# A change to a kernel

A Trainium2 kernel in raw Bass. Each change is traced through the code before it is run; then its result is given, and at the end why.

## The inputs

From the reference program:

~~~python
kernel_name = 'mk_lm_tower_d1_tok_ids512_r4_9d927a'
~~~

The reference program's inputs, by name, type and shape:

~~~text
x: int32 [2, 2048]
L0_tok_weight: float32 [64, 128]
L0_tok_end_ids: int32 [2]
L0_attn_Wq: float32 [8, 16]
L0_attn_Wk: float32 [8, 16]
L0_attn_Wv: float32 [8, 16, 16]
L0_attn_Wm: float32 [128, 128]
L0_ffn_ln_g: float32 [128]
L0_ffn_ln_b: float32 [128]
L0_ffn_w_r: float32 [8, 128]
L0_ffn_b_r: float32 [8]
L0_ffn_W1: float32 [8, 128, 512]
L0_ffn_b1: float32 [8, 512]
L0_ffn_W2: float32 [8, 512, 128]
L0_ffn_b2: float32 [8, 128]
~~~

## The kernel

This version passes the check below. Parts that the changes do not touch are left out, as marked.

~~~python
from contextlib import ExitStack
import numpy as np
import concourse.bass as bass
from concourse import mybir
F32 = mybir.dt.float32
F32R = mybir.dt.float32r
BF16 = mybir.dt.bfloat16
I32 = mybir.dt.int32
ALU = mybir.AluOpType
ACT = mybir.ActivationFunctionType
AX = mybir.AxisListType
P = 128
B, T, D = 2, 2048, 128
SYM = 64
STATES = 3
CLS = STATES * SYM
ROWS = B * CLS
NT = ROWS // P
H, HD = 8, 16
HA = HD + 1
VB = 2 * HA
LOW = 32
KR = LOW + B * H
Q_HI, Q_LO = 2 * LOW, 3 * LOW
E, DH = 8, 512
FT = DH // P
J = T // P
EPS = 1e-5
HALF = 64
PAIRS = H // 2
ABSENT = 1e18
BANK = 512
UNITS = NT * PAIRS
GR = LOW + E
HT = 2 * B
def build(nc, x, weight, end_ids, columns, wv, wm, b_r, w1, ffn_columns, w2, out):
    ctx = ExitStack()
    with ctx:
        def sb(name, shape, dt=F32):
            return ctx.enter_context(nc.sbuf_tensor(name, shape, dt))
        def sem(name):
            return ctx.enter_context(nc.semaphore(name))
        ps = ctx.enter_context(nc.psum_tensor("ps", [P, 8, BANK], F32))
# ... lines 44 to 59 left out
        ident = sb("ident", [P, P])
# ... lines 61 to 64 left out
        iota_part = sb("iota_part", [P, 1])
# ... lines 66 to 72 left out
        before = sb("before", [P, E, E])
        neg_half = sb("neg_half", [P, NT])
        warm = sb("warm", [P, 1])
        warm2 = sb("warm2", [P, 1])
# ... lines 77 to 95 left out
        cls_dram = nc.dram_tensor("cls_dram", [1, B * J * P], BF16).ap()
# ... lines 97 to 106 left out
        h0 = sb("h0", [P, NT, D])
        u_h0 = sb("u_h0", [P, NT, D])
        kq_cols = sb("kq_cols", [P, 4, LOW])
        keys_hl = sb("keys_hl", [P, STATES, SYM], F32R)
        key_side = sb("key_side", [P, STATES, H, SYM], F32R)
        query_side = sb("query_side", [P, ROWS], F32R)
        count = sb("count", [P, B * STATES])
        v_rows = sb("v_rows", [P, STATES * D])
        count_half = sb("count_half", [P, B * STATES, 2])
        v_cnt = sb("v_cnt", [P, STATES, PAIRS, P])
        base_scale = sb("base_scale", [P, NT])
        base_shift = sb("base_shift", [P, NT])
        prob = sb("prob", [P, PAIRS, STATES, ROWS])
        prob_flat = prob[:].rearrange("p k s q -> p (k s q)")
        iota_sym = (prob_flat[:, 0:SYM * B * J // 2].bitcast(BF16)
                    .rearrange("p (c t) -> p c t", c=SYM))
        hot_sym = (prob_flat[:, SYM * B * J // 2:SYM * B * J].bitcast(BF16)
                   .rearrange("p (c t) -> p c t", c=SYM))
        closest = sb("closest", [P, NT, H])
# ... lines 126 to 130 left out
        h1 = sb("h1", [P, NT, D])
        stats3 = sb("stats3", [P, NT, 6])
        mv3 = sb("mv3", [P, NT, 2])
        var3 = sb("var3", [P, NT, 2])
        rstd3 = sb("rstd3", [P, NT, 2])
        hn = sb("hn", [P, NT, D])
        hn_t = sb("hn_t", [P, ROWS])
        hn_hi = sb("hn_hi", [P, ROWS], F32R)
        hn_lo = sb("hn_lo", [P, ROWS], F32R)
        logit = sb("logit", [P, NT, E])
        above = sb("above", [P, NT, E, E])
        tie = xn[:].rearrange("p k d -> p (k d)")[:, 0:NT * E * E].rearrange("p (t o e) -> p t o e", t=NT, o=E)
        rank = sb("rank", [P, NT, E])
        top = sb("top", [P, NT, 1])
        shifted = sb("shifted", [P, NT, E])
        e_exp = sb("e_exp", [P, NT, E])
        chosen = sb("chosen", [P, NT, E])
        gsum = sb("gsum", [P, NT, 1])
        grec = sb("grec", [P, NT, 1])
        gate = sb("gate", [P, NT, P])
        gates_hl = sb("gates_hl", [P, ROWS], F32R)
        term = sb("term", [P, 2, ROWS])
        acc = sb("acc", [P, ROWS])
        gate_bc = sb("gate_bc", [P, 2, ROWS])
        tab = sb("tab", [P, NT, 2, D], F32R)
        w1_flat = w1_f[:].rearrange("p e f -> p (e f)")
        hid = w1_flat[:, 0:2 * FT * ROWS].rearrange("p (k t r) -> p k t r", k=2, t=FT)
        base = w1_flat[:, 2 * FT * ROWS:2 * FT * ROWS + ROWS].rearrange("p (t d) -> p t d", t=NT)
# ... lines 159 to 186 left out
        xnt_ready = sem("xnt_ready")
        twice_ready = sem("twice_ready")
        kq_zero = sem("kq_zero")
        kq_ready = sem("kq_ready")
        row_masks = sem("row_masks")
        query_zero = sem("query_zero")
        batch_rows = sem("batch_rows")
        queryrow_done = sem("queryrow_done")
        query_split = sem("query_split")
        value_zero = sem("value_zero")
        xb_ready = sem("xb_ready")
        moments_done = sem("moments_done")
        side_ready = sem("side_ready")
        last_side = sem("last_side")
        direct_done = sem("direct_done")
        closest_ready = sem("closest_ready")
        turned_done = sem("turned_done")
        square_ready = sem("square_ready")
        near_ready = sem("near_ready")
# ... lines 206 to 225 left out
        o_done = sem("o_done")
        base_coef = sem("base_coef")
        u_ready = sem("u_ready")
        headst_done = sem("headst_done")
        headst_ready = sem("headst_ready")
        heads_ready = sem("heads_ready")
        att_done = sem("att_done")
        att_read = sem("att_read")
        h1_ready = sem("h1_ready")
        base_ready = sem("base_ready")
        baset_done = sem("baset_done")
        baset_ready = sem("baset_ready")
        hn_ready = sem("hn_ready")
        hnt_done = sem("hnt_done")
        hnt_ready = sem("hnt_ready")
        hn_split = sem("hn_split")
        logit_done = sem("logit_done")
        logit_read = sem("logit_read")
        shifted_ready = sem("shifted_ready")
        gexp_ready = sem("gexp_ready")
        gate_zero = sem("gate_zero")
        gate_ready = sem("gate_ready")
        gatet_done = sem("gatet_done")
        gate_split = sem("gate_split")
        w1_hi_ready = sem("w1_hi_ready")
        w1_lo_ready = sem("w1_lo_ready")
        up_done = sem("up_done")
        gelu_ready = sem("gelu_ready")
        down_done = sem("down_done")
# ... lines 255 to 270 left out
        BK_QUERY, BK_KEY = 4, 3
        DIRECT_BANKS = (0, 1)
        TURNED_BANKS = (2, 4, 5)
        NEAR_BANKS = (3, 2, 1)
        O_BANKS = (7, 6)
        CHAIN_BANKS = (3, 0, 3)
        ROUTE_BANKS = (4, 5, 4)
        TILE_COLS = (slice(0, P), slice(P, 2 * P), slice(HALF, HALF + P))
        HOT_RUN = J // 2
        HOT_STEPS = HT * J // HOT_RUN
        Y_GROUPS = B * J // 2
        OUTPUTS = [(0, 1), (1, 1)] + [(g, 2) for g in range(2, Y_GROUPS - 2, 2)] + [(Y_GROUPS - 2, 1), (Y_GROUPS - 1, 1)]
        SMALL = 3
        def heads_parts(i):
            return (1, 3, 4)[i]
        def tile(i):
            return slice(i * P, (i + 1) * P)
        def att_bank(i):
            return CHAIN_BANKS[i]
        def direct_bank(n):
            return ps[:, DIRECT_BANKS[n % 2], 0:CLS * 2]
        def turned_bank(n):
            return ps[:, TURNED_BANKS[n % 3], 0:ROWS]
# ... lines 294 to 317 left out
        def _(pool):
            n = 0
            def step(ins):
                nonlocal n
                n += 1
                ins.then_inc(pool_step, 1)
            def settle():
                pool.wait_ge(pool_step, n)
            G = nc.gpsimd
# ... lines 327 to 372 left out
            G.memset(keys_hl[Q_LO:Q_LO + H].bitcast(F32), -1.0).then_inc(key_zero, 1)
            pool.wait_ge(key_zero, 2)
            G.memset(gate[:], 0.0).then_inc(gate_zero, 1)
            pool.wait_ge(var_ready, 1)
            G.tensor_tensor(rstd[:, 1, 0:2], var[:, 1, 0:2], neg_half[:, 0:2], ALU.pow).then_inc(rstd_ready, 1)
            def low_w1(e):
                pool.wait_ge(w1_hi_ready, e + 1)
                G.tensor_tensor(w1_lo[:, e], w1_f[:, e], w1_hi[:, e].bitcast(F32), ALU.subtract).then_inc(w1_lo_ready, 1)
            def roots(i):
                for k in (1, 0):
                    pool.wait_ge(var3_ready, 2 * i + 2 - k)
                    G.tensor_tensor(rstd3[:, i, k:k + 1], var3[:, i, k:k + 1], neg_half[:, 0:1],
                                    ALU.pow).then_inc(rstd3_ready, 1)
            pool.wait_ge(var_ready, 2)
            G.tensor_tensor(rstd[:, 0], var[:, 0], neg_half[:], ALU.pow).then_inc(rstd_ready, 1)
            def weigh_counts():
                pool.wait_ge(values_copied, 2)
                pool.wait_ge(row_masks, 2)
                step(G.tensor_tensor(count_half[:], count[:].unsqueeze(2)
                                     .to_broadcast([P, B * STATES, 2]), half_of_row[:].unsqueeze(1)
                                     .to_broadcast([P, B * STATES, 2]), ALU.mult))
                settle()
                pool.wait_ge(value_zero, 1)
                for b in range(B):
                    G.tensor_copy(v_cnt[:, :, :, b * VB:(b + 1) * VB].rearrange("p s k (m e) -> p s k m e", m=2)[..., HD],
                                  count_half[:, b * STATES:(b + 1) * STATES].unsqueeze(2)
                                  .to_broadcast([P, STATES, PAIRS, 2])).then_inc(v_ready, 1)
            def weigh_values(b):
                heads_of = [P, PAIRS, 2, HD]
                for st in range(STATES):
                    G.tensor_tensor(v_cnt[:, st, :, b * VB:(b + 1) * VB].rearrange("p k (m e) -> p k m e", m=2)[..., 0:HD],
                                    v_rows[:, st * D:(st + 1) * D].rearrange("p (k m e) -> p k m e", k=PAIRS, m=2),
                                    count_half[:, b * STATES + st].unsqueeze(1).unsqueeze(3).to_broadcast(heads_of),
                                    ALU.mult).then_inc(v_ready, 1)
            weigh_counts()
            weigh_values(0)
            weigh_values(1)
            pool.wait_ge(side_ready, PAIRS - 1)
            pool.wait_ge(last_side, 2)
            for e in range(E):
                low_w1(e)
            for i in range(NT):
                roots(i)
            def sum_up(e):
                pool.wait_ge(term_ready, e + 1)
                if e == 0:
                    pool.wait_ge(baset_ready, 1)
                else:
                    pool.wait_ge(acc_ready, e)
                G.tensor_tensor(acc[:], acc[:], term[:, e % 2], ALU.add).then_inc(acc_ready, 1)
            for e in range(E - 2):
                sum_up(e)
        @block.scalar
        def _(act):
            act.dma_start(ends_i[:], end_ids.to_broadcast([P, 2])).then_inc(end_in, 16)
            act.dma_start(cols[:], columns).then_inc(cols_in, 16)
            for dst, src in ((wm_sb[:], wm), (br_row[:], b_r.to_broadcast([P, E])), (ffn_cols[:], ffn_columns)):
                act.dma_start(dst, src).then_inc(small_in, 16)
            act.wait_ge(ident_ready, 2)
            nc.scalar.activation(warm[:], iota_part[:], ACT.Exp, scale=-1.0)
            act.wait_ge(query_zero, 1)
            act.wait_ge(row_masks, 1)
            nc.scalar.activation(query_side[0:KR].rearrange("p (b q) -> p b q", b=B),
                                 batch_of_row[0:KR].unsqueeze(2).to_broadcast([KR, B, CLS]), ACT.Copy).then_inc(batch_rows, 1)
            act.wait_ge(xf_ready, 1)
            nc.scalar.activation(x_b[:], x_f[:].rearrange("p b j -> p (b j)"), ACT.Copy).then_inc(xb_ready, 1)
            nc.scalar.activation(v_cnt[:, :, :, B * VB:P].rearrange("p s k n -> p (s k) n"),
                                 ident[:, 0:P - B * VB].unsqueeze(1).to_broadcast([P, STATES * PAIRS, P - B * VB]),
                                 ACT.Copy, scale=0.0).then_inc(value_zero, 1)
            for n, (a, z) in enumerate(((0, 2), (2, 3))):
                act.wait_ge(h0_done, n + 1)
                nc.scalar.activation(h0[:, a:z], ps[:, BK_H0, a * D:z * D].rearrange("p (t d) -> p t d", d=D),
                                     ACT.Copy).then_inc(h0_ready, 1)
            def high_w1(e):
                act.wait_ge(w1_in[e // 2], 16)
                nc.scalar.activation(w1_hi[:, e], w1_f[:, e], ACT.Copy).then_inc(w1_hi_ready, 1)
            def squares(n):
                k, st = n // STATES, n % STATES
                act.wait_ge(turned_done, n + 1)
                nc.scalar.activation(prob[:, k, st], turned_bank(n), ACT.Square, scale=0.5).then_inc(square_ready, 1)
            def spread_near(i):
                act.wait_ge(closest_ready, PAIRS * (i + 1))
                nc.scalar.activation(near[:, i], closest[:, i].unsqueeze(2).to_broadcast([P, H, SYM]), ACT.Square,
                                     scale=0.5).then_inc(near_ready, 1)
            def exps(i, k):
                act.wait_ge(shift_ready, i * PAIRS + k + 1)
                p = prob[:, k, :, tile(i)]
                nc.scalar.activation(p, p, ACT.Exp, scale=-1.0).then_inc(prob_ready, 1)
            def turn_heads(i):
                act.wait_ge(headst_done, i + 1)
                nc.scalar.activation(heads_t[:, i], ps[:, att_bank(i), 2 * P:3 * P], ACT.Copy).then_inc(headst_ready, 1)
            def take_residual(i):
                act.wait_ge(att_done, i + 1)
                nc.scalar.activation(h1[:, i], ps[:, att_bank(i), 3 * P:4 * P], ACT.Copy).then_inc(h1_ready, 1)
            def take_rows(i):
                act.wait_ge(hnt_done, i + 1)
                nc.scalar.activation(hn_t[:, tile(i)], ps[:, ROUTE_BANKS[i], 0:P], ACT.Identity, scale=g_col,
                                     bias=b_col).then_inc(hnt_ready, 1)
            for e in range(E):
                high_w1(e)
            def residual_base(i):
                if i == 0:
                    act.wait_ge(base_coef, 1)
                nc.scalar.activation(u_h0[:, i], h0[:, i], ACT.Identity, scale=base_scale[:, i:i + 1],
                                     bias=base_shift[:, i:i + 1]).then_inc(u_ready, 1)
            for i in range(NT):
                residual_base(i)
            act.wait_ge(clsrow_done, 1)
            nc.scalar.activation(cls_row[:], ps[0:B * J, BK_CNT, 384:512], ACT.Copy).then_inc(clsrow_ready, 1)
            act.wait_ge(keyrow_done, 1)
            nc.scalar.activation(query_side[Q_HI:Q_LO + H].rearrange("p (b q) -> p b q", b=B),
                                 ps[Q_HI:Q_LO + H, BK_KEY, 0:CLS].unsqueeze(1).to_broadcast([Q_LO + H - Q_HI, B, CLS]),
                                 ACT.Copy).then_inc(query_split, 1)
            def spread_keys(h):
                act.wait_ge(key_split, 2)
                nc.scalar.activation(key_side[:, :, h], keys_hl[:].bitcast(F32), ACT.Copy,
                                     scale=head_of_row[:, h:h + 1]).then_inc(last_side, 1)
            spread_keys(H - 2)
            spread_keys(H - 1)
# ... lines 492 to 494 left out
            act.wait_ge(count_done, 1)
            nc.scalar.activation(count[:], ps[:, BK_CNT, 256:256 + B * STATES], ACT.Copy).then_inc(values_copied, 1)
            act.wait_ge(v_done, 1)
            nc.scalar.activation(v_rows[:], ps[:, BK_QV, 0:STATES * D], ACT.Copy).then_inc(values_copied, 1)
            for n in range(2, 5):
                squares(n)
# ... lines 501 to 507 left out
            exps(0, 3)
            spread_near(2)
            for k in range(PAIRS):
                exps(1, k)
            exps(2, 0)
            exps(2, 1)
            turn_heads(0)
            exps(2, 2)
            exps(2, 3)
            take_residual(0)
            turn_heads(1)
            take_rows(0)
            take_residual(1)
            turn_heads(2)
            take_rows(1)
            take_residual(2)
            take_rows(2)
            act.wait_ge(shifted_ready, 1)
            nc.scalar.activation(e_exp[:], shifted[:], ACT.Exp).then_inc(gexp_ready, 1)
            nc.scalar.activation(warm2[:], iota_part[:], ACT.Gelu)
            act.wait_ge(small_in, 16 * SMALL)
            def take_gates(e):
                act.wait_ge(gateb_done, e + 1)
                if e >= 2:
                    act.wait_ge(term_ready, e - 1)
                nc.scalar.activation(gate_bc[:, e % 2], ps[:, 6, 0:ROWS], ACT.Copy).then_inc(gateb_ready, 1)
            for e in range(E):
                for f in range(FT):
                    n = e * FT + f
                    act.wait_ge(up_done, n + 1)
                    if e >= 2:
                        act.wait_ge(down_done, n - 2 * FT + 1)
                    nc.scalar.activation(hid[:, e % 2, f], ps[:, n % 4, 0:ROWS], ACT.Gelu,
                                         bias=b1_col[:, e, f:f + 1]).then_inc(gelu_ready, 1)
                    if e == 2 and f == 0:
                        act.wait_ge(baset_done, 1)
                        nc.scalar.activation(acc[:], ps[:, 6, 0:ROWS], ACT.Copy).then_inc(baset_ready, 1)
                    if e >= 2 and f == (2 if e == 2 else 1):
                        take_gates(e - 2)
            take_gates(E - 2)
            take_gates(E - 1)
            for g in range(Y_GROUPS):
                act.wait_ge(y_done, g + 1)
                nc.scalar.activation(y[:, g * 2 // J, g * 2 % J:g * 2 % J + 2],
                                     ps[:, (g + NT) % 8, :].rearrange("p (j k d) -> p j k d", j=2, k=2)[:, :, 0],
                                     ACT.Copy).then_inc(y_hi, 1)
        @block.vector
        def _(dve):
            n = 0
            def step(ins):
                nonlocal n
                n += 1
                ins.then_inc(dve_step, 1)
            def settle():
                dve.wait_ge(dve_step, n)
            V = nc.vector
# ... lines 564 to 570 left out
            V.tensor_reduce(batch_of_row[:], ident[:].rearrange("p (j b h) -> p b j h", b=B, h=H), AX.XY,
                            ALU.add).then_inc(row_masks, 1)
            settle()
            for s, k in ((1, 1), (2, 0)):
# ... lines 575 to 580 left out
            V.tensor_tensor(gather[:], ident[0:SYM, 0:SYM].unsqueeze(1).to_broadcast(blocks),
                            end_hot[:].unsqueeze(2).to_broadcast(blocks), ALU.add).then_inc(gather_ready, 1)
            dve.wait_ge(xf_ready, 1)
            step(V.tensor_scalar(code0[:], x_f[:], ends_f[:, 0:1], 2.0, ALU.is_equal, ALU.mult))
# ... lines 585 to 590 left out
            for b in range(B):
                V.tensor_tensor_scan(local[:, b, ::-1], no_end[:, b, ::-1], code[:, b, ::-1], 0.0,
                                     ALU.mult, ALU.add).then_inc(total_ready, 1)
            def hot_symbols(b):
                half = slice(b * J, (b + 1) * J)
                V.tensor_tensor(hot_sym[:, :, half], x_b[:, half].unsqueeze(1).to_broadcast([P, SYM, J]),
                                iota_sym[:, :, half], ALU.is_equal).then_inc(hot_ready, 1)
            dve.wait_ge(xb_ready, 1)
            hot_symbols(0)
            dve.wait_ge(total_done, 1)
            step(V.tensor_copy(total_row[:], ps[0:B, BK_CNT, 0:P]))
            settle()
            step(V.tensor_scalar(total_none[:], total_row[:], 0.0, None, ALU.is_equal))
            settle()
            V.tensor_tensor_scan(carry_row[:, 0:P][:, ::-1], total_none[:, ::-1], total_row[:, ::-1], 0.0,
                                 ALU.mult, ALU.add).then_inc(carry_ready, 1)
            def moments(src, i, st, m):
                step(V.bn_stats(st[:, i], src))
                settle()
                step(V.bn_aggr(m[:, i], st[:, i]))
                settle()
            dve.wait_ge(h0_ready, 1)
            for i in range(2):
                V.bn_stats(stats[:, i], h0[:, i]).then_inc(moments_done, 1)
            dve.wait_ge(carry_done, 1)
            step(V.tensor_copy(carry[:], ps[:, BK_XNT, 2 * P:2 * P + B]))
            settle()
            for b in range(B):
                step(V.tensor_tensor_scan(final[:, b, ::-1], no_end[:, b, ::-1], code[:, b, ::-1],
                                          carry[:, b:b + 1], ALU.mult, ALU.add))
# ... lines 621 to 625 left out
            settle()
            V.tensor_scalar(var[:, 1, 0:2], mv[:, 0:2, 1], 1.0 + EPS, EPS * EPS, ALU.mult, ALU.add).then_inc(var_ready, 1)
            dve.wait_ge(iota_ready, 2)
            codes = [P, J, B, STATES]
# ... lines 630 to 633 left out
            for i in range(2):
                V.tensor_scalar(xn[:, i], h0[:, i], mv[:, i, 0:1], rstd[:, 1, i:i + 1], ALU.subtract,
                                ALU.mult).then_inc(xn_ready, 1)
            dve.wait_ge(cols_in, 16)
            dve.wait_ge(mask_ready, 1)
            dve.wait_ge(kq_zero, 1)
            V.tensor_scalar(kq_cols[:, 0:2, 0:B * H].rearrange("p g (b h) -> p g b h", b=B),
                            head_mask[:].unsqueeze(1).unsqueeze(1).to_broadcast([P, 2, B, H]), wk_col, None,
                            ALU.mult).then_inc(kq_ready, 1)
            V.tensor_scalar(kq_cols[:, 2:4, 0:H], head_mask[:].unsqueeze(1).to_broadcast([P, 2, H]), wq_col, None,
                            ALU.mult).then_inc(kq_ready, 1)
            dve.wait_ge(wv_in, 16)
            V.tensor_tensor(wv_diag[:].rearrange("p (h e) -> p h e", h=H), wv_rows[:].unsqueeze(1).to_broadcast([P, H, HD]),
# ... lines 647 to 676 left out
            def residual_coefficients():
                dve.wait_ge(rstd_ready, 2)
                step(V.tensor_scalar(base_scale[:], rstd[:, 0], 1.0, None, ALU.add))
                V.scalar_tensor_tensor(out=base_shift[:], in0=mv[:, :, 0], scalar=-1.0, in1=rstd[:, 0], op0=ALU.mult,
                                       op1=ALU.mult).then_inc(base_coef, 1)
# ... lines 682 to 690 left out
            def query_low():
                dve.wait_ge(query_split, 1)
                V.tensor_tensor(query_side[Q_LO:Q_LO + H].rearrange("p (b q) -> p b q", b=B),
                                ps[Q_LO:Q_LO + H, BK_KEY, 0:CLS].unsqueeze(1).to_broadcast([H, B, CLS]),
                                query_side[Q_LO:Q_LO + H].bitcast(F32).rearrange("p (b q) -> p b q", b=B),
                                ALU.subtract).then_inc(query_split, 1)
            def spread_keys(k):
                pair = [P, STATES, 2, SYM]
                V.tensor_tensor(key_side[:, :, 2 * k:2 * k + 2], keys_hl[:].bitcast(F32).unsqueeze(2).to_broadcast(pair),
                                head_of_row[:, 2 * k:2 * k + 2].unsqueeze(1).unsqueeze(3).to_broadcast(pair),
                                ALU.mult).then_inc(side_ready, 1)
            def closest_keys(i, k):
                n = i * PAIRS + k
                dve.wait_ge(direct_done, n + 1)
                V.tensor_reduce(closest[:, i, 2 * k:2 * k + 2],
                                direct_bank(n).rearrange("p (s m c) -> p m s c", s=STATES, m=2), AX.XY, ALU.min,
                                apply_absolute_value=True).then_inc(closest_ready, 1)
            def shift(i, k):
                dve.wait_ge(square_ready, STATES * (k + 1))
                dve.wait_ge(neart_done, i + 1)
                p = prob[:, k, :, tile(i)]
                V.tensor_tensor(p, p, ps[:, NEAR_BANKS[i], k * P:(k + 1) * P].unsqueeze(1).to_broadcast([P, STATES, P]),
                                ALU.subtract).then_inc(shift_ready, 1)
            def class_ids():
                for t, a, z, own, first in ((0, 0, P, 1, 0), (1, 0, HALF, 1, P), (1, HALF, P, 0, -1), (2, 0, HALF, 0, -1),
                                            (2, HALF, P, 1, -HALF), (3, 0, P, 1, HALF)):
                    step(V.tensor_scalar(hot_id[a:z, t:t + 1], iota_part[a:z], float(own), float(first), ALU.mult,
                                         ALU.add))
            def normalise_heads(i):
                dve.wait_ge(o_done, PAIRS * (i + 1))
                o = (ps[:, O_BANKS[i % 2]].rearrange("p (k n) -> p k n", k=PAIRS)[:, :, 0:B * VB]
                     .rearrange("p k (b m e) -> p b k m e", b=B, m=2))
                rows = ((0, P, i // 2),) if i != 1 else ((0, HALF, 0), (HALF, P, 1))
                for a, z, b in rows:
                    step(V.reciprocal(rden[a:z, i], o[a:z, b, :, :, HD]))
                settle()
                for a, z, b in rows:
                    V.tensor_tensor(heads[a:z, i], o[a:z, b, :, :, 0:HD], rden[a:z, i].unsqueeze(3)
                                    .to_broadcast([z - a, PAIRS, 2, HD]), ALU.mult).then_inc(heads_ready, 1)
            def residual(i):
                dve.wait_ge(att_done, i + 1)
                dve.wait_ge(h1_ready, i + 1)
                moments(h1[:, i], i, stats3, mv3)
                V.tensor_scalar(var3[:, i, 1:2], mv3[:, i, 1:2], 1.0 + EPS, EPS * EPS, ALU.mult, ALU.add).then_inc(var3_ready, 1)
                V.tensor_scalar(var3[:, i, 0:1], mv3[:, i, 1:2], EPS, None, ALU.add).then_inc(var3_ready, 1)
            def double_norm(i):
                dve.wait_ge(rstd3_ready, 2 * i + 1)
                V.tensor_scalar(hn[:, i], h1[:, i], mv3[:, i, 0:1], rstd3[:, i, 1:2], ALU.subtract, ALU.mult).then_inc(hn_ready, 1)
            def split_rows(i):
                c = slice(i * P, (i + 1) * P)
                dve.wait_ge(hnt_ready, i + 1)
                V.tensor_copy(hn_hi[:, c], hn_t[:, c]).then_inc(hn_split, 1)
                dve.wait_ge(hn_split, 2 * i + 1)
                V.tensor_tensor(hn_lo[:, c], hn_t[:, c], hn_hi[:, c].bitcast(F32), ALU.subtract).then_inc(hn_split, 1)
            def read_logits(i):
                dve.wait_ge(logit_done, i + 1)
                V.tensor_tensor(logit[:, i], ps[:, ROUTE_BANKS[i], P:P + E], br_row[:], ALU.add).then_inc(logit_read, 1)
            def base_rows(i):
                dve.wait_ge(rstd3_ready, 2 * i + 2)
                step(V.tensor_scalar(w_ln[:, i], h1[:, i], mv3[:, i, 0:1], rstd3[:, i, 0:1], ALU.subtract, ALU.mult))
                settle()
                V.tensor_tensor(base[:, i], h1[:, i], w_ln[:, i], ALU.add).then_inc(base_ready, 1)
            spread_keys(0)
            query_low()
# ... lines 755 to 758 left out
                closest_keys(u // PAIRS, u % PAIRS)
            for k in range(PAIRS):
                shift(0, k)
                closest_keys(2, k)
            for k in range(PAIRS):
                shift(1, k)
            normalise_heads(0)
            for k in range(PAIRS):
                shift(2, k)
            dve.wait_ge(small_in, 16 * SMALL)
            residual(0)
            normalise_heads(1)
            double_norm(0)
            normalise_heads(2)
            residual(1)
            split_rows(0)
            double_norm(1)
            residual(2)
            read_logits(0)
            split_rows(1)
            double_norm(2)
            read_logits(1)
            base_rows(0)
            split_rows(2)
            read_logits(2)
            base_rows(1)
            dve.wait_ge(logit_read, NT)
            step(V.tensor_reduce(top[:, :, 0], logit[:], AX.X, ALU.max))
            settle()
            V.tensor_tensor(shifted[:], logit[:], top[:].to_broadcast([P, NT, E]), ALU.subtract).then_inc(shifted_ready, 1)
            pairs = [P, NT, E, E]
            other = logit[:].unsqueeze(2).to_broadcast(pairs)
            own = logit[:].unsqueeze(3).to_broadcast(pairs)
            step(V.tensor_tensor(tie, other, own, ALU.is_equal))
            step(V.tensor_tensor(above[:], other, own, ALU.is_gt))
            settle()
            step(V.tensor_tensor(tie, tie, before[:].unsqueeze(1).to_broadcast(pairs), ALU.mult))
            settle()
            step(V.tensor_tensor(above[:], above[:], tie, ALU.add))
            settle()
            step(V.tensor_reduce(rank[:], above[:], AX.X, ALU.add))
            settle()
            dve.wait_ge(gexp_ready, 1)
            step(V.scalar_tensor_tensor(out=chosen[:], in0=rank[:], scalar=2.0, in1=e_exp[:], op0=ALU.is_lt,
                                        op1=ALU.mult))
            settle()
            step(V.tensor_reduce(gsum[:, :, 0], chosen[:], AX.X, ALU.add))
            settle()
            step(V.reciprocal(grec[:], gsum[:]))
            settle()
            dve.wait_ge(gate_zero, 1)
            twice = [P, NT, 2, E]
            V.tensor_tensor(gate[:, :, 0:2 * LOW].rearrange("p t (g e) -> p t g e", e=LOW)[:, :, :, 0:E], chosen[:].unsqueeze(2).to_broadcast(twice),
                            grec[:].unsqueeze(3).to_broadcast(twice), ALU.mult).then_inc(gate_ready, 1)
            def weigh(e, rows=slice(0, ROWS)):
                dve.wait_ge(down_done, FT * (e + 1))
                dve.wait_ge(gateb_ready, e + 1)
                if e >= 2:
                    dve.wait_ge(acc_ready, e - 1)
                V.scalar_tensor_tensor(out=term[:, e % 2, rows], in0=ps[:, 4 + e % 2, rows],
                                       scalar=b2_col[:, e:e + 1], in1=gate_bc[:, e % 2, rows],
                                       op0=ALU.add, op1=ALU.mult).then_inc(term_ready, 1)
            def one_hot(g):
                t, j = g // (J // HOT_RUN), g % (J // HOT_RUN) * HOT_RUN
                dve.wait_ge(clsall_in, 16)
                k = t // 2 * J + j
                V.tensor_scalar(hot[:, t, j:j + HOT_RUN], cls_all[:, k:k + HOT_RUN],
                                hot_id[:, t:t + 1], None, ALU.is_equal).then_inc(hot_out, 1)
            base_rows(2)
            dve.wait_ge(pick_zero, 1)
            V.tensor_copy(pick[0:LOW], ident[0:LOW, 0:E]).then_inc(pick_ready, 1)
            V.tensor_copy(pick[LOW:GR], ident[LOW:GR, LOW:GR]).then_inc(pick_ready, 1)
            dve.wait_ge(gatet_done, NT)
            V.tensor_copy(gates_hl[:], ps[:, 6, 0:ROWS]).then_inc(gate_split, 1)
            dve.wait_ge(gate_split, 1)
            V.tensor_tensor(gates_hl[LOW:GR], ps[LOW:GR, 6, 0:ROWS], gates_hl[LOW:GR].bitcast(F32),
                            ALU.subtract).then_inc(gate_split, 1)
            class_ids()
            settle()
# ... lines 838 to 857 left out
        def _(pe):
            M = nc.tensor.matmul
# ... lines 860 to 862 left out
            def embed(i):
                return M(ps[:, BK_H0, i * D:(i + 1) * D], gathered[:, TILE_COLS[i]], emb[:], start=True, stop=True)
# ... lines 865 to 897 left out
            def values():
                pe.wait_ge(diag_ready, 1)
                pe.wait_ge(twice_ready, 1)
                for st in range(STATES):
                    mm = M(ps[:, BK_QV, st * D:(st + 1) * D], xn_twice[:, st].rearrange("p m c -> p (m c)"), wv_diag[:],
                           start=True, stop=True)
                mm.then_inc(v_done, 1)
            def wait_side(k):
                if k < PAIRS - 1:
                    pe.wait_ge(side_ready, k + 1)
                else:
                    pe.wait_ge(last_side, 2)
            def direct(n):
                i, k = n // PAIRS, n % PAIRS
                if i == 0:
                    wait_side(k)
                if n == 0:
                    pe.wait_ge(query_split, 2)
                    pe.wait_ge(batch_rows, 1)
                if n >= 2:
                    pe.wait_ge(closest_ready, n - 1)
                M(direct_bank(n), query_side[:, tile(i)],
                  key_side[:, :, 2 * k:2 * k + 2].rearrange("p s m c -> p s (m c)"), start=True,
                  stop=True).then_inc(direct_done, 1)
            def turned(n):
                k, st = n // STATES, n % STATES
                wait_side(k)
                if n >= 3:
                    pe.wait_ge(square_ready, n - 2)
                elif n == 1:
                    pe.wait_ge(h0_ready, 2)
                elif n == 2:
                    pe.wait_ge(twice_ready, 1)
                M(turned_bank(n), key_side[:, st, 2 * k:2 * k + 2].rearrange("p m c -> p (m c)"), query_side[:],
                  start=True, stop=True).then_inc(turned_done, 1)
            def turn_near(i):
                pe.wait_ge(near_ready, i + 1)
                if i == 0:
                    pe.wait_ge(key_split, 2)
                elif i == 1:
                    pe.wait_ge(square_ready, PAIRS * STATES - 2)
                for k in range(PAIRS):
                    mm = nc.tensor.transpose(ps[:, NEAR_BANKS[i], k * P:(k + 1) * P],
                                             near[:, i, 2 * k:2 * k + 2].rearrange("p m c -> p (m c)"), ident[:])
                mm.then_inc(neart_done, 1)
            def weighted(i, k):
                pe.wait_ge(prob_ready, i * PAIRS + k + 1)
                if i == 0 and k == 0:
                    pe.wait_ge(clsrow_ready, 1)
                    pe.wait_ge(v_ready, B + B * STATES)
                if k == 0 and i >= 2:
                    pe.wait_ge(heads_ready, heads_parts(i - 2))
                for st in range(STATES):
                    mm = M(ps[:, O_BANKS[i % 2], k * P:(k + 1) * P], prob[:, k, st, tile(i)], v_cnt[:, st, k],
                           start=(st == 0), stop=(st == STATES - 1))
                mm.then_inc(o_done, 1)
            def turn_back(i):
                pe.wait_ge(heads_ready, heads_parts(i))
                if i == 0:
                    pe.wait_ge(shift_ready, PAIRS)
                nc.tensor.transpose(ps[:, att_bank(i), 2 * P:3 * P], heads[:, i].rearrange("p k m d -> p (k m d)"),
                                    ident[:]).then_inc(headst_done, 1)
            def output(i):
                pe.wait_ge(headst_ready, i + 1)
                if i == 0:
                    pe.wait_ge(small_in, 16 * SMALL)
                pe.wait_ge(u_ready, i + 1)
                M(ps[:, att_bank(i), 3 * P:4 * P], heads_t[:, i], wm_sb[:], start=True, stop=False)
                M(ps[:, att_bank(i), 3 * P:4 * P], ident[:], u_h0[:, i], start=False, stop=True).then_inc(att_done, 1)
            def turn_rows(i):
                pe.wait_ge(hn_ready, i + 1)
                if i == 2:
                    pe.wait_ge(logit_read, 1)
                nc.tensor.transpose(ps[:, ROUTE_BANKS[i], 0:P], hn[:, i], ident[:]).then_inc(hnt_done, 1)
            def route(i):
                pe.wait_ge(hnt_ready, i + 1)
                M(ps[:, ROUTE_BANKS[i], P:P + E], hn_t[:, i * P:(i + 1) * P], wr_t, start=True, stop=True).then_inc(logit_done, 1)
# ... lines 975 to 981 left out
                turned(n)
            turn_near(1)
            for k in range(PAIRS):
                weighted(0, k)
            turn_near(2)
            weighted(1, 0)
            weighted(1, 1)
            turn_back(0)
            weighted(1, 2)
            output(0)
            weighted(1, 3)
            weighted(2, 0)
            weighted(2, 1)
            weighted(2, 2)
            turn_back(1)
            weighted(2, 3)
            output(1)
            turn_rows(0)
            turn_back(2)
            route(0)
            output(2)
            turn_rows(1)
            route(1)
            def up(e, f, rows=slice(0, ROWS)):
                k = e * FT + f
                pe.wait_ge(w1_lo_ready, e + 1)
                if k >= 4:
                    pe.wait_ge(gelu_ready, k - 3)
                dst = ps[:, k % 4, rows]
                c = slice(f * P, (f + 1) * P)
                M(dst, w1_hi[:, e, c], hn_hi[:, rows], start=True, stop=False)
                M(dst, w1_hi[:, e, c], hn_lo[:, rows], start=False, stop=False)
                return M(dst, w1_lo[:, e, c], hn_hi[:, rows], start=False, stop=True)
            def down(e, f):
                if f == 0:
                    pe.wait_ge(w2_in[e // 2], 32)
                    if e >= 2:
                        pe.wait_ge(term_ready, e - 1)
                pe.wait_ge(gelu_ready, FT * e + f + 1)
                M(ps[:, 4 + e % 2, 0:ROWS], w2_f[:, e, f], hid[:, e % 2, f], start=(f == 0),
                  stop=(f == FT - 1)).then_inc(down_done, 1)
            def gates(e):
                if e >= 1:
                    pe.wait_ge(gateb_ready, e)
                else:
                    pe.wait_ge(baset_ready, 1)
                    pe.wait_ge(pick_ready, 2)
                M(ps[:, 6, 0:ROWS], pick[:, e:e + 1].to_broadcast([P, P]), gates_hl[:], start=True,
                  stop=True).then_inc(gateb_done, 1)
# ... lines 1031 to 1040 left out
            def turn_base():
                pe.wait_ge(gate_split, 2)
                pe.wait_ge(base_ready, NT)
                for i in range(NT):
                    mm = nc.tensor.transpose(ps[:, 6, i * P:(i + 1) * P], base[:, i], ident[:])
                mm.then_inc(baset_done, 1)
            def turn_gates():
                pe.wait_ge(gate_ready, 1)
                for i in range(NT):
                    nc.tensor.transpose(ps[:, 6, i * P:(i + 1) * P], gate[:, i], ident[:]).then_inc(gatet_done, 1)
            for e in range(1, E):
                for f in range(FT):
# ... lines 1053 to 1090 left out
def kernel(**inputs):
# ... lines 1092 to 1109 left out
    for name, a in laid.items():
        a = np.ascontiguousarray(a)
        arrays[f"in_{name}"] = a
        args.append(nc.dram_tensor(f"in_{name}", a.shape, mybir.dt.from_np(a.dtype), kind="ExternalInput").ap())
    args.append(nc.dram_tensor("out_y", (B, T, D), F32, kind="ExternalOutput").ap())
# ... lines 1115 to 1118 left out
~~~

## The check

Each version is built for the chip and then run in the instruction-level simulator with its race detector on. The run must end, and the outputs must be finite and agree with the reference within bounds. A version can fail by a data race, a semaphore race, a deadlock, NaN or inf, wrong values, a read of memory that it has not written, or a refusal by the build. The simulator fills memory that was never written with NaN and refuses most reads of bytes that still belong to an earlier tile.

## Change 1, to the kernel above

~~~diff
--- before.py
+++ after.py
@@ -113,7 +113,7 @@
         count = sb("count", [P, B * STATES])
         v_rows = sb("v_rows", [P, STATES * D])
         count_half = sb("count_half", [P, B * STATES, 2])
-        v_cnt = sb("v_cnt", [P, STATES, PAIRS, P])
+        v_cnt = sb("v_cnt", [P, STATES, PAIRS, B * VB])
         base_scale = sb("base_scale", [P, NT])
         base_shift = sb("base_shift", [P, NT])
         prob = sb("prob", [P, PAIRS, STATES, ROWS])
@@ -141,12 +141,11 @@
         above = sb("above", [P, NT, E, E])
         tie = xn[:].rearrange("p k d -> p (k d)")[:, 0:NT * E * E].rearrange("p (t o e) -> p t o e", t=NT, o=E)
         rank = sb("rank", [P, NT, E])
-        top = sb("top", [P, NT, 1])
-        shifted = sb("shifted", [P, NT, E])
-        e_exp = sb("e_exp", [P, NT, E])
-        chosen = sb("chosen", [P, NT, E])
-        gsum = sb("gsum", [P, NT, 1])
-        grec = sb("grec", [P, NT, 1])
+        pair_half = sb("pair_half", [P, NT, E])
+        pair_logit = sb("pair_logit", [P, NT, E])
+        pair_sum = sb("pair_sum", [P, NT, 1])
+        pair_gap = sb("pair_gap", [P, NT, E])
+        pair_tanh = sb("pair_tanh", [P, NT, E])
         gate = sb("gate", [P, NT, P])
         gates_hl = sb("gates_hl", [P, ROWS], F32R)
         term = sb("term", [P, 2, ROWS])
@@ -193,7 +192,6 @@
         batch_rows = sem("batch_rows")
         queryrow_done = sem("queryrow_done")
         query_split = sem("query_split")
-        value_zero = sem("value_zero")
         xb_ready = sem("xb_ready")
         moments_done = sem("moments_done")
         side_ready = sem("side_ready")
@@ -232,6 +230,7 @@
         att_done = sem("att_done")
         att_read = sem("att_read")
         h1_ready = sem("h1_ready")
+        mean_read = sem("mean_read")
         base_ready = sem("base_ready")
         baset_done = sem("baset_done")
         baset_ready = sem("baset_ready")
@@ -241,8 +240,8 @@
         hn_split = sem("hn_split")
         logit_done = sem("logit_done")
         logit_read = sem("logit_read")
-        shifted_ready = sem("shifted_ready")
-        gexp_ready = sem("gexp_ready")
+        gap_ready = sem("gap_ready")
+        tanh_ready = sem("tanh_ready")
         gate_zero = sem("gate_zero")
         gate_ready = sem("gate_ready")
         gatet_done = sem("gatet_done")
@@ -392,7 +391,6 @@
                                      .to_broadcast([P, B * STATES, 2]), half_of_row[:].unsqueeze(1)
                                      .to_broadcast([P, B * STATES, 2]), ALU.mult))
                 settle()
-                pool.wait_ge(value_zero, 1)
                 for b in range(B):
                     G.tensor_copy(v_cnt[:, :, :, b * VB:(b + 1) * VB].rearrange("p s k (m e) -> p s k m e", m=2)[..., HD],
                                   count_half[:, b * STATES:(b + 1) * STATES].unsqueeze(2)
@@ -436,9 +434,6 @@
                                  batch_of_row[0:KR].unsqueeze(2).to_broadcast([KR, B, CLS]), ACT.Copy).then_inc(batch_rows, 1)
             act.wait_ge(xf_ready, 1)
             nc.scalar.activation(x_b[:], x_f[:].rearrange("p b j -> p (b j)"), ACT.Copy).then_inc(xb_ready, 1)
-            nc.scalar.activation(v_cnt[:, :, :, B * VB:P].rearrange("p s k n -> p (s k) n"),
-                                 ident[:, 0:P - B * VB].unsqueeze(1).to_broadcast([P, STATES * PAIRS, P - B * VB]),
-                                 ACT.Copy, scale=0.0).then_inc(value_zero, 1)
             for n, (a, z) in enumerate(((0, 2), (2, 3))):
                 act.wait_ge(h0_done, n + 1)
                 nc.scalar.activation(h0[:, a:z], ps[:, BK_H0, a * D:z * D].rearrange("p (t d) -> p t d", d=D),
@@ -462,7 +457,7 @@
                 act.wait_ge(headst_done, i + 1)
                 nc.scalar.activation(heads_t[:, i], ps[:, att_bank(i), 2 * P:3 * P], ACT.Copy).then_inc(headst_ready, 1)
             def take_residual(i):
-                act.wait_ge(att_done, i + 1)
+                act.wait_ge(mean_read, i + 1)
                 nc.scalar.activation(h1[:, i], ps[:, att_bank(i), 3 * P:4 * P], ACT.Copy).then_inc(h1_ready, 1)
             def take_rows(i):
                 act.wait_ge(hnt_done, i + 1)
@@ -514,17 +509,15 @@
             turn_heads(0)
             exps(2, 2)
             exps(2, 3)
+            nc.scalar.activation(warm2[:], iota_part[:], ACT.Gelu)
             take_residual(0)
             turn_heads(1)
             take_rows(0)
+            turn_heads(2)
             take_residual(1)
-            turn_heads(2)
             take_rows(1)
             take_residual(2)
             take_rows(2)
-            act.wait_ge(shifted_ready, 1)
-            nc.scalar.activation(e_exp[:], shifted[:], ACT.Exp).then_inc(gexp_ready, 1)
-            nc.scalar.activation(warm2[:], iota_part[:], ACT.Gelu)
             act.wait_ge(small_in, 16 * SMALL)
             def take_gates(e):
                 act.wait_ge(gateb_done, e + 1)
@@ -534,6 +527,9 @@
             for e in range(E):
                 for f in range(FT):
                     n = e * FT + f
+                    if n == 3:
+                        act.wait_ge(gap_ready, 1)
+                        nc.scalar.activation(pair_tanh[:], pair_gap[:], ACT.Tanh).then_inc(tanh_ready, 1)
                     act.wait_ge(up_done, n + 1)
                     if e >= 2:
                         act.wait_ge(down_done, n - 2 * FT + 1)
@@ -604,11 +600,6 @@
             settle()
             V.tensor_tensor_scan(carry_row[:, 0:P][:, ::-1], total_none[:, ::-1], total_row[:, ::-1], 0.0,
                                  ALU.mult, ALU.add).then_inc(carry_ready, 1)
-            def moments(src, i, st, m):
-                step(V.bn_stats(st[:, i], src))
-                settle()
-                step(V.bn_aggr(m[:, i], st[:, i]))
-                settle()
             dve.wait_ge(h0_ready, 1)
             for i in range(2):
                 V.bn_stats(stats[:, i], h0[:, i]).then_inc(moments_done, 1)
@@ -729,12 +720,15 @@
                                     .to_broadcast([z - a, PAIRS, 2, HD]), ALU.mult).then_inc(heads_ready, 1)
             def residual(i):
                 dve.wait_ge(att_done, i + 1)
-                dve.wait_ge(h1_ready, i + 1)
-                moments(h1[:, i], i, stats3, mv3)
+                V.bn_stats(stats3[:, i], ps[:, att_bank(i), 3 * P:4 * P]).then_inc(mean_read, 1)
+                dve.wait_ge(mean_read, i + 1)
+                step(V.bn_aggr(mv3[:, i], stats3[:, i]))
+                settle()
                 V.tensor_scalar(var3[:, i, 1:2], mv3[:, i, 1:2], 1.0 + EPS, EPS * EPS, ALU.mult, ALU.add).then_inc(var3_ready, 1)
                 V.tensor_scalar(var3[:, i, 0:1], mv3[:, i, 1:2], EPS, None, ALU.add).then_inc(var3_ready, 1)
             def double_norm(i):
                 dve.wait_ge(rstd3_ready, 2 * i + 1)
+                dve.wait_ge(h1_ready, i + 1)
                 V.tensor_scalar(hn[:, i], h1[:, i], mv3[:, i, 0:1], rstd3[:, i, 1:2], ALU.subtract, ALU.mult).then_inc(hn_ready, 1)
             def split_rows(i):
                 c = slice(i * P, (i + 1) * P)
@@ -765,11 +759,11 @@
             normalise_heads(0)
             for k in range(PAIRS):
                 shift(2, k)
+            normalise_heads(1)
             dve.wait_ge(small_in, 16 * SMALL)
             residual(0)
-            normalise_heads(1)
+            normalise_heads(2)
             double_norm(0)
-            normalise_heads(2)
             residual(1)
             split_rows(0)
             double_norm(1)
@@ -783,9 +777,6 @@
             read_logits(2)
             base_rows(1)
             dve.wait_ge(logit_read, NT)
-            step(V.tensor_reduce(top[:, :, 0], logit[:], AX.X, ALU.max))
-            settle()
-            V.tensor_tensor(shifted[:], logit[:], top[:].to_broadcast([P, NT, E]), ALU.subtract).then_inc(shifted_ready, 1)
             pairs = [P, NT, E, E]
             other = logit[:].unsqueeze(2).to_broadcast(pairs)
             own = logit[:].unsqueeze(3).to_broadcast(pairs)
@@ -798,18 +789,21 @@
             settle()
             step(V.tensor_reduce(rank[:], above[:], AX.X, ALU.add))
             settle()
-            dve.wait_ge(gexp_ready, 1)
-            step(V.scalar_tensor_tensor(out=chosen[:], in0=rank[:], scalar=2.0, in1=e_exp[:], op0=ALU.is_lt,
+            step(V.scalar_tensor_tensor(out=pair_logit[:], in0=rank[:], scalar=2.0, in1=logit[:], op0=ALU.is_lt,
                                         op1=ALU.mult))
-            settle()
-            step(V.tensor_reduce(gsum[:, :, 0], chosen[:], AX.X, ALU.add))
-            settle()
-            step(V.reciprocal(grec[:], gsum[:]))
-            settle()
+            step(V.tensor_scalar(pair_half[:], rank[:], 2.0, 0.5, ALU.is_lt, ALU.mult))
+            settle()
+            step(V.tensor_reduce(pair_sum[:, :, 0], pair_logit[:], AX.X, ALU.add))
+            settle()
+            V.scalar_tensor_tensor(out=pair_gap[:], in0=pair_sum[:].to_broadcast([P, NT, E]), scalar=-0.5, in1=logit[:],
+                                   op0=ALU.mult, op1=ALU.add).then_inc(gap_ready, 1)
+            dve.wait_ge(tanh_ready, 1)
             dve.wait_ge(gate_zero, 1)
             twice = [P, NT, 2, E]
-            V.tensor_tensor(gate[:, :, 0:2 * LOW].rearrange("p t (g e) -> p t g e", e=LOW)[:, :, :, 0:E], chosen[:].unsqueeze(2).to_broadcast(twice),
-                            grec[:].unsqueeze(3).to_broadcast(twice), ALU.mult).then_inc(gate_ready, 1)
+            step(V.scalar_tensor_tensor(out=pair_half[:], in0=pair_tanh[:], scalar=1.0, in1=pair_half[:], op0=ALU.add, op1=ALU.mult))
+            settle()
+            V.tensor_copy(gate[:, :, 0:2 * LOW].rearrange("p t (g e) -> p t g e", e=LOW)[:, :, :, 0:E],
+                          pair_half[:].unsqueeze(2).to_broadcast(twice)).then_inc(gate_ready, 1)
             def weigh(e, rows=slice(0, ROWS)):
                 dve.wait_ge(down_done, FT * (e + 1))
                 dve.wait_ge(gateb_ready, e + 1)
@@ -948,7 +942,7 @@
                 if k == 0 and i >= 2:
                     pe.wait_ge(heads_ready, heads_parts(i - 2))
                 for st in range(STATES):
-                    mm = M(ps[:, O_BANKS[i % 2], k * P:(k + 1) * P], prob[:, k, st, tile(i)], v_cnt[:, st, k],
+                    mm = M(ps[:, O_BANKS[i % 2], k * P:k * P + B * VB], prob[:, k, st, tile(i)], v_cnt[:, st, k],
                            start=(st == 0), stop=(st == STATES - 1))
                 mm.then_inc(o_done, 1)
             def turn_back(i):
@@ -988,16 +982,14 @@
             weighted(1, 1)
             turn_back(0)
             weighted(1, 2)
+            weighted(1, 3)
             output(0)
-            weighted(1, 3)
-            weighted(2, 0)
-            weighted(2, 1)
-            weighted(2, 2)
+            for k in range(PAIRS):
+                weighted(2, k)
             turn_back(1)
-            weighted(2, 3)
             output(1)
+            turn_back(2)
             turn_rows(0)
-            turn_back(2)
             route(0)
             output(2)
             turn_rows(1)
@@ -1015,6 +1007,8 @@
             def down(e, f):
                 if f == 0:
                     pe.wait_ge(w2_in[e // 2], 32)
+                    if e == 0:
+                        pe.wait_ge(logit_read, NT)
                     if e >= 2:
                         pe.wait_ge(term_ready, e - 1)
                 pe.wait_ge(gelu_ready, FT * e + f + 1)
~~~

### Trace

1. Inventory, in diff order.
- `v_cnt` shrinks from [P, 3, 4, 128] to [P, 3, 4, 68].
- `top`, `shifted`, `e_exp`, `chosen`, `gsum` and `grec` go. `pair_half`, `pair_logit`, `pair_sum`, `pair_gap` and `pair_tanh` arrive.
- `value_zero` goes with its ACT writer and Pool wait.
- `mean_read`, `gap_ready` and `tanh_ready` arrive; `shifted_ready` and `gexp_ready` go.
- ACT: `take_residual` waits on `mean_read`. `warm2` moves up, `turn_heads(2)` precedes `take_residual(1)`, and a Tanh sits before gelu n=3.
- DVE: `moments` is deleted and `residual` reads PSUM. `double_norm` waits on `h1_ready`, `normalise_heads(1)` and `(2)` move earlier, and the gate arithmetic is new.
- PE: `weighted` writes 68 columns, the chain is reordered, and `down(0,0)` waits for `logit_read` 3.

2. Is every byte of the smaller `v_cnt` written? B*VB = 68. `weigh_counts` writes element HD=16 of each 17-wide group, and `weigh_values` writes 0:16. Two batches of two heads cover 4*17 = 68. `v_ready` reaches 2+6 = 8, and `weighted(0,0)` waits for `B + B * STATES` = 8. The removed zero fill covered only columns 68 to 127. The Pool still waits `values_copied` 2, which comes later on ACT than the deleted write, so no useful order is lost.

3. Do the output shapes match, and does anyone read the columns no longer written? `k * P:k * P + B * VB` is 68 wide against a 68-wide moving operand. `normalise_heads` takes `[:, :, 0:B * VB]`. Each k group finishes its three matmuls before the next `start=True` clears the bank's bits, so no partial sum is open. The unwritten columns have no printed reader.

4. Is `bn_stats` legal on PSUM? It has one PSUM input of 128 fp32 values in bank 3 or 0 and an SBUF output. VectorE may take one tensor input from PSUM, which the Trainium skill's PSUM page allows. `residual(i)` waits `att_done` i+1, and `mean_read` i+1 holds `bn_aggr`. `settle()` holds the reads of `mv3`.

5. Do ACT and DVE collide in that bank? ACT waits `mean_read` i+1 before its copy, so the DVE read has completed. Tile 0 uses bank 3, tile 1 bank 0 and tile 2 bank 3.

6. `turn_back(2)` now precedes `turn_rows(0)`. The latter used to give `hn_ready` 1, hence `h1_ready` 1, before bank 3 was reused. Can the transpose hit ACT's `take_residual(0)` read of bank 3? `turn_back(2)` follows `output(1)`, which waits `headst_ready` 2. That count comes from `turn_heads(1)`, placed after `take_residual(0)` on ACT. ACT is a strict FIFO, so its completion should cover the earlier copy. The kernel leans on the same engine ordering for `base_scale`, whose reader waits only for the following instruction's `base_coef`; that is DVE, so it only supports the reading. The DVE read of tile 0 is covered directly: `heads_ready` 4 comes from `normalise_heads(2)`, after the wait for `mean_read` 1. No conflict follows.

7. Wait cycle, first trips. PE reaches `weighted(1,1)`, then `turn_back(0)` (heads 1, shift 4), `weighted(1,2)`, `weighted(1,3)` and `output(0)` (headst 1). ACT gives headst 1 before `exps(2,2)`. DVE runs the four `shift(2,k)` and then `normalise_heads(1)` on `o_done` 8, before `residual(0)`. PE `weighted(2,0..3)` needs `prob_ready` 9 to 12, all issued before ACT's `take_residual(0)`. That copy needs `mean_read` 1, hence only `output(0)`.

8. Middle and last trips. `turn_back(1)` needs heads 3, already available; `turn_heads(1)` releases `output(1)`. `normalise_heads(2)` needs `o_done` 12 and gives heads 4 to `turn_back(2)`. DVE `double_norm(0)` needs h1 1 and rstd3 1, then `turn_rows(0)` runs. ACT `take_rows(0)`, then `turn_heads(2)`, find their producers issued. `residual(1)` releases `take_residual(1)`. `output(2)` and `turn_rows(1)` follow with headst 3 and hn 2. `residual(2)` gives mean 3, then h1 3, before `double_norm(2)`. No cycle appears. The calls of `turn_rows(2)` and `route(2)` are left out.

9. Could gelu's early start block the router? Before, every gelu followed `shifted_ready`, so the PE could not need any gelu before `route(2)`. `take_rows(2)` still precedes gelu 0. At n=3 ACT waits `gap_ready`, which needs `logit_read` 3 and DVE work only. DVE then waits `tanh_ready`, which needs gelus 0, 1 and 2, hence `up_done` 3. The tile-0 expert calls appear to lie in lines left out; `turn_gates` is defined after that gap, so its call cannot precede them there. This closes on the visible structure.

10. What did the removed `shifted_ready` wait protect? `down(0,0)` writes bank 4, where logits 0 and 2 sit; bank 5 holds logit 1. The new `pe.wait_ge(logit_read, NT)` covers both, including `down(1,*)` later in PE order. `up` writes banks 0 to 3. Any earlier guard through `h1_ready` or `hn_ready` now also implies the DVE read, since h1 follows mean_read.

11. `hid` aliases `w1_f`, and gelu starts earlier. Slot 0 covers elements 0 to 1535, which are experts 0 to 2. Does Pool still read them? `roots` follow all eight `low_w1` in Pool order, and `up` needs rows normalised with `rstd3`. Each `low_w1` and root covers the same 128 partitions, so each core finishes its share in order. ACT's own `high_w1` reads are covered by the same chain: each `low_w1` waits for its read through `w1_hi_ready`, and ACT waits `up_done` before each gelu. The overlay is safe as before.

12. Gate arithmetic. For chosen logits a and b, `pair_sum` = a+b. `pair_gap` for a is a-(a+b)/2 = (a-b)/2. `0.5*(1+tanh((a-b)/2))` is the two-way softmax weight. Unchosen entries have `pair_half` 0 and a finite tanh. With a=2, b=0: tanh(1)=0.7616, gate 0.8808, and exp(0)/(exp(0)+exp(-2)) = 0.8808.

13. Hazards in that block. `pair_logit` and `pair_half` are both stepped before one `settle()`, `pair_sum` has its own, and `gap_ready` guards the ACT read. In-place `pair_half` matches element for element and is settled before the copy into `gate`. Shapes are [P,3,2,8] on both sides. `gate_zero` is still waited for.

14. Does another call to `moments` remain? The printed callers are gone. Tile 2's statistics of `h0` are computed in lines left out, and a call there would be a missing name. The same holds for removed names in other hidden parts. The printed lines show none.

15. Space falls: `v_cnt` loses 12*60*4 = 2880 bytes per partition against a few hundred bytes of changes elsewhere. The semaphore count rises by one minus one, plus two minus two, so it is unchanged.

16. Weighing: no visible fault. The riskiest new access is `turn_back(2)` on bank 3 against `take_residual(0)`, closed by `pe.wait_ge(headst_ready, i + 1)` in `output(1)` with ACT's queue order. The remaining doubt is unseen uses of `moments` and the unseen PE order. A pass is expected.

Verdict before the run: it passes the check (chance of passing: 83 in 100).

### Result

The version passed the check.

## Why change 1 passed

A near version failed with a data race:

~~~text
PsumBankConflict: PSUM bank conflict (core 0): PE WRITE(ps) and the earlier DVE READ(ps) both use PSUM bank 4, partitions 0-31, and nothing orders them: the earlier instruction is DVE instruction #112 and engine PE is only synchronized with DVE instructions through #111.
Prior Instruction I-696 : DVE TensorTensor wait:S[logit_done]>=3 out=[dt.float32@logit_set+16:[[24, 128], [1, 8]]] in=[dt.float32@ps_set+2176:[[4096, 128], [1, 8]], dt.float32@br_row_set:[[8, 128], [1, 8]]] op=AluOpType.add  update:S[logit_read]++1
[cut]
~~~

From that version to this one:

~~~diff
--- before.py
+++ after.py
@@ -528,5 +528,5 @@
                 for f in range(FT):
                     n = e * FT + f
-                    if n == 2:
+                    if n == 3:
                         act.wait_ge(gap_ready, 1)
                         nc.scalar.activation(pair_tanh[:], pair_gap[:], ACT.Tanh).then_inc(tanh_ready, 1)
@@ -1008,4 +1008,6 @@
                 if f == 0:
                     pe.wait_ge(w2_in[e // 2], 32)
+                    if e == 0:
+                        pe.wait_ge(logit_read, NT)
                     if e >= 2:
                         pe.wait_ge(term_ready, e - 1)
~~~

The change takes away ACT's wait on `shifted_ready`, which stood before every expert Gelu. That wait did a second job. `shifted_ready` came after `dve.wait_ge(logit_read, NT)` on DVE, and `down` waits for `gelu_ready`. So no `down` matmul could start before the three `read_logits` had finished.

With Gelu 0 free to run once its `up` is done, `gelu_ready` 1 says nothing about the last logit read. `down(0, f)` writes `ps[:, 4 + e % 2, 0:ROWS]`, which is bank 4. `ROUTE_BANKS = (4, 5, 4)` puts logits 0 and 2 there too.

The near version lacks the wait in `down`. Its message names the DVE read: it waits `logit_done` >= 3 and reads from `ps_set+2176`, which is 4*512 + 128, the `P:P + E` columns of bank 4. The PE write is not named; it is likely `down(0,0)`. PE was ordered only through DVE #111, one short of that read.

This version adds `pe.wait_ge(logit_read, NT)` for `e == 0`, so PE has observed all three reads before its first expert write to bank 4 or, later in PE order, bank 5. The rule that an overlapping PE write and DVE read of one bank and quadrant must be ordered comes from the message and from the Trainium skill's page on PSUM, which calls it a hardware error.

The trace in hindsight. The forecast was right. Step 10 decided it: it asked what the removed `shifted_ready` wait had protected, placed logits 0 and 2 in bank 4 and logit 1 in bank 5, and closed both with `pe.wait_ge(logit_read, NT)`. The near version's race confirms that concern. The final weighing instead names `turn_back(2)` against `take_residual(0)` as the riskiest access; no run shown fails there.

Steps 8, 9 and 14 rested partly on left-out lines: the calls of `turn_rows(2)` and `route(2)`, the first expert's PE order, and possible hidden uses of `moments`. The pass settles, for the simulator, that no deadlock, missing name or reported race arises from them.

To carry over. When a change removes a wait ahead of a chain of producers, list which PSUM bank reuse that wait ordered indirectly, and check that the engine reusing the bank is still ordered after the last read, by its own wait for that read or through a chain of other waits.
